# A change to a kernel

A Trainium2 kernel in raw Bass. Each change is traced through the code before it is run; then its result is given, and at the end why.

## The inputs

From the reference program:

~~~python
kernel_name = 'mk_prb_d1_jaxref_r4_63addc'
_drawn_inputs = setup_inputs
def setup_inputs(seed: int=0):
    np.random.seed(seed)
    _w = jnp.asarray
    def _L0_attn_setup():
        import jax, jax.numpy as jnp
        import numpy as np
        N_HEADS = 16
        ROPE_BASE = 10000.0
        def _rope(x):
            B, L, H, Dh = x.shape
            half = Dh // 2
            inv_freq = 1.0 / ROPE_BASE ** (jnp.arange(0, half, dtype=jnp.float32) / half)
            ang = jnp.arange(L, dtype=jnp.float32)[:, None] * inv_freq[None, :]
            cos = jnp.concatenate([jnp.cos(ang), jnp.cos(ang)], axis=-1).astype(x.dtype)
            sin = jnp.concatenate([jnp.sin(ang), jnp.sin(ang)], axis=-1).astype(x.dtype)
            cos = cos[None, :, None, :]
            sin = sin[None, :, None, :]
            x1, x2 = (x[..., :half], x[..., half:])
            rot = jnp.concatenate([-x2, x1], axis=-1)
            return x * cos + rot * sin
        key = jax.random.key(seed)
        k1, k2, k3 = jax.random.split(key, 3)
        B, L, D = (2, 512, 256)
        x = jax.random.normal(k1, (B, L, D), dtype=jnp.float32)
        w_qkv = jax.random.normal(k2, (3 * D, D), dtype=jnp.float32) * D ** (-0.5)
        w_out = jax.random.normal(k3, (D, D), dtype=jnp.float32) * D ** (-0.5)
        return {'x': x, 'w_qkv': w_qkv, 'w_out': w_out}
    _L0_attn_in = _L0_attn_setup()
    def _L0_ffn_setup():
        import jax, jax.numpy as jnp
        import numpy as np
        DIM = 256
        HIDDEN = 768
        SCALE = 1.0 / 127.0
        def _dequant(w_int, dtype):
            return w_int.astype(dtype) * jnp.asarray(SCALE, dtype)
        key = jax.random.key(seed)
        k_x, k_g, k_u, k_d = jax.random.split(key, 4)
        x = jax.random.normal(k_x, (4, 512, DIM), dtype=jnp.float32)
        w_gate = jax.random.randint(k_g, (HIDDEN, DIM), -127, 128, dtype=jnp.int32)
        w_up = jax.random.randint(k_u, (HIDDEN, DIM), -127, 128, dtype=jnp.int32)
        w_down = jax.random.randint(k_d, (DIM, HIDDEN), -127, 128, dtype=jnp.int32)
        return {'x': x, 'w_gate': w_gate, 'w_up': w_up, 'w_down': w_down}
    _L0_ffn_in = _L0_ffn_setup()
    _d = {'L0_attn_x': _L0_attn_in['x'], 'L0_attn_w_qkv': _L0_attn_in['w_qkv'], 'L0_attn_w_out': _L0_attn_in['w_out'], 'L0_ffn_w_gate': _L0_ffn_in['w_gate'], 'L0_ffn_w_up': _L0_ffn_in['w_up'], 'L0_ffn_w_down': _L0_ffn_in['w_down']}
    _x0 = _d['L0_attn_x']
    _d['L0_attn_x'] = jax.random.normal(jax.random.fold_in(jax.random.key(seed), 1), (4, 2048, 256), dtype=_x0.dtype)
    del _x0
    return _d
def setup_inputs(seed=0):
    import zlib
    import numpy as np
    out = dict(_drawn_inputs(seed))
    spreads = {}
    factors = {'L0_attn_w_qkv': 8.0, 'L0_attn_w_out': 8.0}
    for name, (base, spread) in spreads.items():
        noise = np.random.default_rng([zlib.crc32(name.encode()), seed]).standard_normal(out[name].shape)
        drawn = base * np.exp(spread * noise) if base else spread * noise
        out[name] = jnp.asarray(drawn.astype(out[name].dtype))
    for name, factor in factors.items():
        out[name] = (out[name] * factor).astype(out[name].dtype)
    return out
~~~

## The kernel

This version passes the check below. Parts that the changes do not touch are left out, as marked.

~~~python
from contextlib import ExitStack
import concourse.bass as bass
from concourse import mybir
F32 = mybir.dt.float32
BF16 = mybir.dt.bfloat16
F16 = mybir.dt.float16
I32 = mybir.dt.int32
ALU = mybir.AluOpType
ACT = mybir.ActivationFunctionType
AX = mybir.AxisListType
RMAX = bass.bass_isa.ReduceOp.max
P = 128
DH = 16
# ... lines 14 to 23 stand in the diff
UNROLL = SLOTS * TILES
PRODUCTS = [(0, 0), (0, 1), (1, 0)]
EXACT_PRODUCTS = [(0, 0), (1, 0)]
# ... lines 27 to 32 stand in the diff
EXPONENT = 0x7F800000
TWO_EXPONENTS = float(254 << 23)
def layer_program(nc, x, w_qkv, w_out, w_gate, w_up, w_down, cos_tab, sin_tab, ident_in, out, y_dram, qk_dram):
    TOKENS, D = x.shape
    HID = w_gate.shape[0]
    H = D // DH
    KT = D // P
    HT = HID // P
    NT = TOKENS // P
    NBLK = NT // BLK
    HEADS = (TOKENS // (TILES * P)) * H
    SCALE = float(DH) ** -0.5
# ... lines 45 to 48 left out
    keep = ExitStack()
    def sb(stack, name, shape, dt=F32):
        return stack.enter_context(nc.sbuf_tensor(name, shape, dt))
    def sem(name):
        return keep.enter_context(nc.semaphore(name))
    PAIRS = BLK + HT
    PAIR_BANK = [6, 4, 2, 6, 4, 2, 6, 4, 2, 4]
    DOWN_BANK = [6, 7, 2, 3]
    H_BUFS = 4
    PREFIX = 3
# ... lines 59 to 69 stand in the diff
    o0 = 0
    wqkvT = w16[:, :, o0:o0 + KT * 3 * D].rearrange("p a (k e) -> p a k e", k=KT)
# ... lines 72 to 75 left out
    wdT = sb(sa, "wdT", [P, 2, HT, D], F16)
# ... lines 77 to 90 left out
    pow_m = sb(sa, "pow_m", [P, 3])
    inv_m = sb(sa, "inv_m", [P, 3])
    scale_m = sb(sa, "scale_m", [P, 3])
    fix_m = sb(sa, "fix_m", [P, 3])
    cos_t = sb(sa, "cos_t", [P, NT, DH // 2])
    sin_t = sb(sa, "sin_t", [P, NT, DH])
# ... lines 97 to 101 left out
    seed = sb(sa, "seed", [P, BLK], I32)
# ... lines 103 to 105 left out
    xn = sb(sa, "xn", [P, BLK, D])
    xnT = sb(sa, "xnT", [P, 2, KT, BLK * P], F16)
# ... lines 108 to 116 stand in the diff
    y_blk = sb(sa, "y_blk", [P, BLK, D])
    n0 = 0
    nat = {}
    for nm, rows, cols in (("qkv", 3 * D, D), ("o", D, D), ("d", D, HID), ("gi", HID, D), ("ui", HID, D), ("di", D, HID),
                           ("dT", HID, D)):
        n = rows // P * cols
        nat[nm] = v_space[:, n0:n0 + n]
        if nm.endswith("i"):
            nat[nm] = nat[nm].bitcast(I32)
        nat[nm] = nat[nm].rearrange("p (t c) -> p t c", c=cols)
        n0 += n
    n16 = NROW * D // 2
    nat16 = v_space[:, n0:n0 + 2 * n16].bitcast(F16).rearrange("p (a t c) -> p a t c", a=2, c=D)
    n0 += 2 * n16
    wdT32 = nat["dT"]
# ... lines 132 to 147 stand in the diff
    o_blk = sb(sB, "o_blk", [P, 2, BLK, D])
    oT = sb(sB, "oT", [P, 2, KT, BLK * P])
    y_in = sb(sB, "y_in", [P, 2, BLK, D])
    res = sb(sB, "res", [P, 2, BLK, D])
    sB.close()
    psum = keep.enter_context(nc.psum_tensor("psum", [P, 8 * BANK], F32))
    def bank(n, cols=BANK):
        return psum[:, n * BANK:n * BANK + cols]
# ... lines 156 to 158 left out
    wdown_loaded = sem("wdown_loaded")
    wout_loaded = sem("wout_loaded")
# ... lines 161 to 167 stand in the diff
    lo_ready = sem("lo_ready")
    down_ready = sem("down_ready")
# ... lines 170 to 184 left out
    hhi_ready = sem("hhi_ready")
    hlo_ready = sem("hlo_ready")
# ... lines 187 to 195 stand in the diff
    staged_out = sem("staged_out")
    down_full = sem("down_full")
    y_ready = sem("y_ready")
    y_out = sem("y_out")
    b_const = sem("b_const")
    qk_loaded = [sem(f"qk_loaded{s}") for s in range(SLOTS)]
    stab_loaded = sem("stab_loaded")
    s1_full = sem("s1_full")
    s1_used = sem("s1_used")
    s2_full = sem("s2_full")
    s2_used = sem("s2_used")
# ... lines 207 to 210 left out
    stab_step = sem("stab_step")
# ... lines 212 to 250 left out
    def run_steps(eng, step):
        for c in range(PRO):
            step(c, 0)
        if BODIES:
            with eng.Fori(0, BODIES) as i:
                for c in range(PRO, PRO + UNROLL):
# ... lines 257 to 263 stand in the diff
        if n < 2:
            r0, r1 = ((0, 2 * D // P), (2 * D // P, NQ))[n]
# ... lines 266 to 269 left out
    block = keep.enter_context(nc.Block())
    @block.sync
    def _(sp):
        sp.dma_start(ident[:, :], ident_in).then_inc(ident_loaded, 16)
        sp.dma_start(x_ln[:, :, :], x_blocks[0]).then_inc(x_loaded, 16)
        sp.dma_start(nat["qkv"], w_qkv.rearrange("(t p) c -> p t c", p=P)).then_inc(wqkv_loaded, 16)
        sp.dma_start(nat["gi"], w_gate.rearrange("(t p) c -> p t c", p=P)).then_inc(wgate_loaded, 16)
        sp.dma_start(nat["ui"], w_up.rearrange("(t p) c -> p t c", p=P)).then_inc(wup_loaded, 16)
        sp.dma_start(nat["di"], w_down.rearrange("(t p) c -> p t c", p=P)).then_inc(wdown_loaded, 16)
        sp.dma_start(nat["o"], w_out.rearrange("(t p) c -> p t c", p=P)).then_inc(wout_loaded, 16)
        sp.dma_start(cos_t[:, :, :], cos_tab).then_inc(tables_loaded, 16)
        sp.dma_start(sin_t[:, :, :], sin_tab).then_inc(tables_loaded, 16)
        def load_x(k):
            sp.wait_ge(xn_ready, k)
            sp.dma_start(x_ln[:, :, :], x_blocks[k]).then_inc(x_loaded, 16)
        def block_a(k, left):
            if left >= 2:
                load_x(k + 2)
            sp.wait_ge(partsT_saved, BLK * (k + 1))
            for qg in range(2 * KT):
                dst = qk_dram[qg // KT, :, (qg % KT) * P:(qg % KT + 1) * P, bass.ds(k * (BLK * P), BLK * P)]
                sp.dma_start(dst.rearrange("a r n -> r a n"), staged[:, :, qg, :]).then_inc(staged_out, 16)
            sp.wait_ge(y_ready, BLK * (k + 1))
            sp.dma_start(y_blocks[k], y_blk[:, :, :]).then_inc(y_out, 16)
            if left >= 1:
                sp.dma_start(x_res[:, :, :], x_blocks[k + 1]).then_inc(xres_loaded, 16)
        sp.dma_start(x_res[:, :, :], x_blocks[0]).then_inc(xres_loaded, 16)
        load_x(1)
        block_a(0, 2)
        with sp.Fori(1, NBLK - 2) as k:
# ... lines 300 to 302 left out
        sp.wait_ge(staged_out, 16 * N_STAGED * NBLK)
        sp.wait_ge(y_out, 16 * NBLK)
        sp.wait_ge(down_full, BLK * NBLK)
        def load_head(hl, i):
            h = hl + SLOTS * i
            s = hl % SLOTS
# ... lines 309 to 328 stand in the diff
            load_y(0, j)
        for hl in range(SLOTS):
            load_stab(hl, 0)
            load_head(hl + 2, 0)
        with sp.Fori(0, HEADS // SLOTS - 2) as i:
            for hl in range(SLOTS, 2 * SLOTS):
                load_stab(hl, i)
                load_head(hl + 2, i)
        for hl in range(HEADS - SLOTS, HEADS):
            load_stab(hl, 0)
            if hl + 2 < HEADS:
                load_head(hl + 2, 0)
        def store_out(n, j):
            sp.wait_ge(res_ready, 2 * (2 * n + j + 1))
            sp.dma_start(out_blocks[2 * n + j], res[:, j]).then_inc(res_out[j], 16)
# ... lines 344 to 349 left out
        for j in range(2):
            sp.wait_ge(res_out[j], 16 * (NBLK // 2))
    @block.tensor
    def _(pe):
        def turn_x(k, first):
# ... lines 355 to 357 left out
            for c in range(KT):
                for t in range(BLK):
                    mm = pe.transpose(bank(c)[:, t * P:(t + 1) * P], xn[:, t, c * P:(c + 1) * P], ident[:, :])
                mm.then_inc(xT_full, 1)
# ... lines 362 to 367 left out
        for k in range(KT):
            for j in range(D // P):
                n = k * (D // P) + j
                mm = pe.transpose(bank(0)[:, n * P:(n + 1) * P], nat["o"][:, j, k * P:(k + 1) * P], ident[:, :])
        mm.then_inc(wd_full, 1)
        for k in range(HT):
            for j in range(D // P):
# ... lines 375 to 381 stand in the diff
            if grp >= 4:
                pe.wait_ge(wt_saved, grp - 3)
            for j in range(8):
                a, r, c = wt_blocks[8 * grp + j]
                mm = pe.transpose(bank(4 + grp % 4).bitcast(F16)[:, j * P:(j + 1) * P], nat16[:, a, r, c * P:(c + 1) * P],
                                  identh[:, :])
            mm.then_inc(wt_full, 1)
        pe.wait_ge(wt_saved, WG)
        pe.wait_ge(wd_saved, 1 + HT)
        def block_a(k, last, ffn_products):
# ... lines 392 to 405 left out
            for t in range(BLK):
# ... lines 407 to 410 left out
                for dst, e0, e1 in ((bank(a), 0, 2 * D), (bank(a + 1, D), 2 * D, 3 * D)):
                    for c in range(KT):
                        for n, (xp, wp) in enumerate(PRODUCTS):
                            mm = pe.matmul(dst, xnT[:, xp, c, t * P:(t + 1) * P], wqkvT[:, wp, c, e0:e1],
                                           start=(c == 0 and n == 0), stop=(c == KT - 1 and n == 2))
                mm.then_inc(pair_full, 1)
            for j in range(HT):
                a = take_pair(BLK + j)
                for w, dst in ((wgT, a), (wuT, a + 1)):
                    for c in range(KT):
                        for n, (xp, wp) in enumerate(ffn_products):
                            mm = pe.matmul(bank(dst), w[:, wp, c, j * P:(j + 1) * P], xnT[:, xp, c, :],
                                           start=(c == 0 and n == 0), stop=(c == KT - 1 and n == len(ffn_products) - 1))
                mm.then_inc(pair_full, 1)
                if 1 <= j <= BLK:
                    t = j - 1
                    pe.wait_ge(parts_ready, BLK * k + t + 1)
                    if t == 0:
                        pe.wait_ge(xT_saved, KT * (k + 1))
# ... lines 430 to 439 stand in the diff
            def down(t, hidden):
                for j in hidden:
                    for n, (hp, wp) in enumerate(ffn_products):
                        mm = pe.matmul(bank(DOWN_BANK[t], D), hT[:, hp, j, t * P:(t + 1) * P], wdT[:, wp, j, :],
                                       start=(j == 0 and n == 0), stop=(j == HT - 1 and n == len(ffn_products) - 1))
                return mm
            for n in (HT - 2, HT - 1, HT):
# ... lines 447 to 450 left out
                for t in range(PREFIX):
                    mm = down(t, range(HT - 2) if n == HT - 2 else [n - 1])
                    if n == HT:
                        mm.then_inc(down_full, 1)
# ... lines 455 to 462 left out
        lo_bits = pe.value_load(lo_max[0:1, 2, 0:1].bitcast(I32))
        with pe.If(lo_bits == 0):
            blocks_a(EXACT_PRODUCTS)
        with pe.Else():
            blocks_a(PRODUCTS)
        pe.wait_ge(b_const, 5)
        pe.wait_ge(y_ready, BLK * NBLK)
        pe.wait_ge(partsT_saved, BLK * NBLK)
        def turn_o(n, j, first):
            k = 2 * n + j
            pe.wait_ge(c_gathered, k + 1)
# ... lines 474 to 477 left out
            for c in range(KT):
                for t in range(BLK):
                    mm = pe.transpose(bank(2 * j + c)[:, t * P:(t + 1) * P], o_blk[:, j, t, c * P:(c + 1) * P], ident[:, :])
                mm.then_inc(cT_full, 1)
        def project(n, j, first):
# ... lines 483 to 486 left out
            for t in range(BLK):
                for c in range(KT):
                    mm = pe.matmul(psum[:, (4 + 2 * j) * BANK + t * D:(4 + 2 * j) * BANK + (t + 1) * D],
                                   oT[:, j, c, t * P:(t + 1) * P], woT[:, c, :], start=(c == 0), stop=(c == KT - 1))
                if t % 2 == 1:
                    mm.then_inc(proj_full, 1)
# ... lines 493 to 507 stand in the diff
            item = items_before(c)
            def take_bank(item):
                if item >= RING:
                    pe.wait_ge(s2_used, item - RING + 1 + HEAD_ITEMS * SLOTS * i)
                return 4 + item % RING
            if c < N1:
# ... lines 514 to 523 stand in the diff
                pe.wait_ge(acc_saved, h + 1 + SLOTS * i)
                b = take_bank(item)
                for n in range(4):
                    mm = pe.transpose(bank(b)[:, n * P:(n + 1) * P], acc_sb[:, n * P:(n + 1) * P], ident[:, :])
                mm.then_inc(s2_full, 1)
                item += 1
            g2 = c - FIRST2
            for j in range(4):
                if j == 2 and c < N1:
                    max_half(c, i, 1)
# ... lines 534 to 543 stand in the diff
            if 0 <= g3 < N1:
                h, t = divmod(g3, TILES)
                if t == 0:
                    pe.wait_ge(v_ready, h + 1 + SLOTS * i)
                    if h >= 1:
                        pe.wait_ge(acc_saved, h + SLOTS * i)
                pe.wait_ge(s2_used, items_before(c - 1) + extra_items(c - 1) + 4 + HEAD_ITEMS * SLOTS * i)
                for j in range(4):
                    mm = pe.matmul(bank(7)[32 * j:32 * j + 32, :], v_op[:, h % 2, t, :], probs[:, g3 % 2, j * BANK:(j + 1) * BANK],
                                   start=(t == 0), stop=(t == TILES - 1), tile_position=(0, 32 * j))
                mm.then_inc(pv_done, 1)
# ... lines 555 to 558 left out
        pe.wait_ge(s2_used, items_before(STEPS_B))
# ... lines 560 to 570 left out
    def _(act):
        def x_hi(k):
            for c in range(KT):
                act.wait_ge(xT_full, KT * k + c + 1)
                nc.scalar.activation(xnT[:, 0, c, :], bank(c), ACT.Copy, scale=X_SCALE).then_inc(xT_saved, 1)
        x_hi(0)
        act.wait_ge(prep, SCALES_READY)
        for n in range(NSPLIT):
            src, sc, rows = split_unit(n)
            nc.scalar.activation(nat16[:, 0, rows, :], src, ACT.Copy, scale=sc).then_inc(hi_ready, 1)
        act.wait_ge(wd_full, 1)
        nc.scalar.activation(woT[:, :, :].rearrange("p k e -> p (k e)"), bank(0), ACT.Copy).then_inc(wd_saved, 1)
        act.wait_ge(wd_full, 2)
        for j in range(HT):
            nc.scalar.activation(wdT32[:, j, :], psum[:, BANK + j * D:BANK + (j + 1) * D], ACT.Copy,
                                 scale=h_inv[:, j:j + 1]).then_inc(wd_saved, 1)
        w_flat = w16[:, :, :].rearrange("p a n -> p (a n)")
        for grp in range(WG):
            act.wait_ge(wt_full, grp + 1)
            nc.scalar.activation(w_flat[:, grp * 8 * P:(grp + 1) * 8 * P], bank(4 + grp % 4).bitcast(F16),
                                 ACT.Copy).then_inc(wt_saved, 1)
        def h_hi(k, j):
            act.wait_ge(pair_used, PAIRS * k + BLK + j + 1)
            nc.scalar.activation(hT[:, 0, j, :], h32[:, j % H_BUFS, :], ACT.Copy).then_inc(hhi_ready, 1)
        def hi_part(k, t):
            act.wait_ge(qk_ready, BLK * k + t + 1)
            if not (isinstance(k, int) and k == 0):
# ... lines 598 to 605 stand in the diff
                                     scale=gate_fix[:, j:j + 1]).then_inc(silu_ready, 1)
                if 1 <= j <= BLK:
                    t = j - 1
                    if t == 0 and not (isinstance(k, int) and k == 0):
# ... lines 610 to 617 stand in the diff
                    h_hi(k, j)
            if not last:
# ... lines 620 to 623 left out
        block_a(NBLK - 1, True)
        act.wait_ge(down_full, BLK * NBLK)
# ... lines 626 to 631 stand in the diff
                act.wait_ge(s2_full, item + 1 + HEAD_ITEMS * SLOTS * i)
                return 4 + item % RING
            h = head_of(c, SAVE_AT)
            if h is not None:
                act.wait_ge(pv_done, TILES * (h + 1 + SLOTS * i))
                nc.scalar.activation(acc_sb[:, :], bank(7), ACT.Copy).then_inc(acc_saved, 1)
# ... lines 638 to 646 stand in the diff
                if h >= 1:
                    act.wait_ge(o_ready, h + SLOTS * i)
                b = arrived(item)
                nc.scalar.activation(oT_sb[:, :], bank(b), ACT.Copy).then_inc(s2_used, 1)
                item += 1
            g2 = c - FIRST2
            if 0 <= g2 < N1:
                if g2 >= 2:
                    act.wait_ge(pv_done, g2 - 1 + UNROLL * i)
# ... lines 656 to 662 stand in the diff
            k = 2 * n + j
            act.wait_ge(proj_full, 2 * (k - 1))
            for c in range(KT):
                act.wait_ge(cT_full, KT * k + c + 1)
                nc.scalar.activation(oT[:, j, c, :], bank(2 * j + c), ACT.Copy).then_inc(cT_saved, 1)
# ... lines 668 to 670 left out
            for j in range(2):
                save_oT(n, j)
# ... lines 673 to 684 stand in the diff
        pool.wait_ge(mat_reduced, 1)
        nc.gpsimd.partition_all_reduce(down_max[:, 1, :], down_max[:, 0, :], P, RMAX).then_inc(mat_reduced, 1)
        pool.wait_ge(prep, LO_MAX_READY)
        pool.wait_ge(mat_reduced, 2)
        nc.gpsimd.partition_all_reduce(lo_max[:, 2, 0:1], lo_max[:, 1, 0:1], P, RMAX).then_inc(lo_bits_ready, 1)
# ... lines 690 to 701 stand in the diff
            nc.gpsimd.tensor_tensor(hT[:, 1, j, :], h32[:, j % H_BUFS, :], hT[:, 0, j, :], ALU.subtract).then_inc(hlo_ready, 1)
# ... lines 703 to 718 left out
        pool.wait_ge(down_full, BLK * NBLK)
# ... lines 720 to 746 stand in the diff
            split_max(h, False)
    @block.vector
    def _(dve):
# ... lines 750 to 792 left out
        def x_lo(k, c):
            dve.wait_ge(xT_saved, KT * k + c + 1)
            nc.vector.scalar_tensor_tensor(xnT[:, 1, c, :], bank(c), X_SCALE, xnT[:, 0, c, :], ALU.mult,
                                           ALU.subtract).then_inc(xlo_ready, 1)
# ... lines 797 to 802 left out
        def step_done(ins):
            count[0] += 1
            ins.then_inc(prep, 1)
        def wait_prep():
            dve.wait_ge(prep, count[0])
# ... lines 808 to 828 left out
        step_done(nc.vector.tensor_scalar(gate_fix[:, :], pow_gu[:, 0:HT], QUANT_SCALE / (W_SCALE * X_SCALE), None, ALU.mult))
        step_done(nc.vector.tensor_scalar(h_fix[:, :], inv_gu[:, 0:HT], QUANT_SCALE * H_SCALE / (W_SCALE * X_SCALE), None,
                                          ALU.mult))
        step_done(nc.vector.tensor_tensor(pow_prod[:, :], pow_gu[:, 0:HT], pow_gu[:, HT:2 * HT], ALU.mult))
        wait_prep()
        step_done(nc.vector.tensor_scalar(h_inv[:, :], pow_prod[:, :], 1.0 / H_SCALE, None, ALU.mult))
        dve.wait_ge(mat_reduced, 1)
        step_done(nc.vector.tensor_scalar(mat_max[:, 2, :], mat_max[:, 1, :], 1e-30, None, ALU.max))
        wait_prep()
        powers(pow_m[:, 0:2], inv_m[:, 0:2], mat_max[:, 2, :])
# ... lines 839 to 844 stand in the diff
            src, sc, rows = split_unit(n)
            dve.wait_ge(hi_ready, n + 1)
            nc.vector.scalar_tensor_tensor(nat16[:, 1, rows, :], src, sc, nat16[:, 0, rows, :], ALU.mult,
                                           ALU.subtract).then_inc(lo_ready, 1)
        step_done(nc.vector.tensor_reduce(gu_max[:, :], largest[:, NQ:NROW], AX.X, ALU.max))
# ... lines 850 to 857 stand in the diff
        step_done(nc.vector.tensor_scalar(down_max[:, 2, :], down_max[:, 1, :], 1e-30, None, ALU.max))
        wait_prep()
        powers(pow_m[:, 2:3], inv_m[:, 2:3], down_max[:, 2, :])
        wait_prep()
        step_done(nc.vector.tensor_scalar(scale_m[:, 2:3], inv_m[:, 2:3], W_SCALE, None, ALU.mult))
        step_done(nc.vector.tensor_scalar(fix_m[:, 2:3], pow_m[:, 2:3], QUANT_SCALE / W_SCALE, None, ALU.mult))
        wait_prep()
        step_done(nc.vector.tensor_scalar(wdT[:, 0], wdT32, scale_m[:, 2:3], None, ALU.mult))
# ... lines 866 to 873 left out
        def rope(k, t):
            dve.wait_ge(pair_full, PAIRS * k + t + 1)
            if t >= 2 or not (isinstance(k, int) and k == 0):
                dve.wait_ge(qk_ready, BLK * k + t - 1)
            G = 2 * H
            a, b = PAIR_BANK[t], PAIR_BANK[t] + 1
            qk = bank(a).rearrange("p (g s f) -> p g s f", g=G, s=2)
            rc = rot_c[:, t % 2, :].rearrange("p (g s f) -> p g s f", g=G, s=2)
            rsn = rot_s[:, t % 2, :].rearrange("p (g s f) -> p g s f", g=G, s=2)
            tile = k * BLK + t
            HF = DH // 2
            cos = cos_t[:, bass.ds(tile, 1), :].rearrange("p a f -> p (a f)")
            sin = sin_t[:, bass.ds(tile, 1), :].rearrange("p a f -> p (a f)")
            for s in range(2):
                nc.vector.tensor_tensor(rc[:, :, s, :], qk[:, :, s, :], cos.unsqueeze(1).to_broadcast([P, G, HF]), ALU.mult)
            for s in range(2):
                ins = nc.vector.tensor_tensor(rsn[:, :, s, :], qk[:, :, 1 - s, :],
                                              sin[:, s * HF:(s + 1) * HF].unsqueeze(1).to_broadcast([P, G, HF]), ALU.mult)
# ... lines 892 to 912 stand in the diff
            if j >= H_BUFS:
                dve.wait_ge(hlo_ready, HT * k + j - H_BUFS + 1)
            elif not (isinstance(k, int) and k == 0):
                dve.wait_ge(hlo_ready, HT * k)
            nc.vector.scalar_tensor_tensor(h32[:, j % H_BUFS, :], bank(PAIR_BANK[BLK + j] + 1), h_fix[:, j:j + 1], silu[:, j % 2, :],
                                           ALU.mult, ALU.mult).then_inc(pair_used, 1)
        def add_x(k, t):
            dve.wait_ge(down_full, BLK * k + t + 1)
            if t == 0:
                dve.wait_ge(xres_loaded, 16 * (k + 1))
                if not (isinstance(k, int) and k == 0):
                    dve.wait_ge(y_out, 16 * k)
# ... lines 925 to 940 stand in the diff
                for r in range(3):
# ... lines 942 to 950 left out
            nc.vector.tensor_tensor(hT[:, 1, HT - 1, :], h32[:, (HT - 1) % H_BUFS, :], hT[:, 0, HT - 1, :],
                                    ALU.subtract).then_inc(hlo_ready, 1)
# ... lines 953 to 969 left out
        with dve.Fori(1, NBLK - 2) as k:
            block_a(k, 2)
        block_a(NBLK - 2, 1)
        block_a(NBLK - 1, 0)
        dve.wait_ge(b_const, 5)
        def gather(n, j, first):
            k = 2 * n + j
            if not first:
                dve.wait_ge(cT_full, KT * (k - 1))
            nc.vector.tensor_scalar(o_blk[:, j, :, :], o_all[:, bass.ds(k * BLK, BLK), :, :].rearrange("p t h d -> p t (h d)"),
                                    1.0, None, ALU.mult).then_inc(c_gathered, 1)
        def add_y(n, j, first):
# ... lines 982 to 985 left out
            for u in range(2):
                dve.wait_ge(proj_full, 2 * k + u + 1)
                nc.vector.tensor_tensor(res[:, j, 2 * u:2 * u + 2, :], bank(4 + 2 * j + u).rearrange("p (t d) -> p t d", t=2),
                                        y_in[:, j, 2 * u:2 * u + 2, :], ALU.add).then_inc(res_ready, 1)
        def save_first():
            for j in range(2):
                for c in range(KT):
                    dve.wait_ge(cT_full, KT * j + c + 1)
                    nc.vector.tensor_scalar(oT[:, j, c, :], bank(2 * j + c), 1.0, None, ALU.mult).then_inc(cT_saved, 1)
        def step(c, i):
            hl, t = divmod(c, TILES)
            h = head_of(c, TILES)
# ... lines 998 to 1004 stand in the diff
                if h >= 2:
                    dve.wait_ge(pv_done, TILES * (h - 1 + SLOTS * i))
                hh = h + SLOTS * i
                src = v_all[:, bass.ds(sequence_of(hh) * TILES, TILES), bass.ds(hh & (H - 1), 1), :].rearrange("p t a d -> p t (a d)")
                nc.vector.tensor_scalar(v_op[:, h % 2, :, 0:DH], src, 1.0, None, ALU.mult).then_inc(v_ready, 1)
            h = head_of(c, NORM_AT)
            if h is not None:
                g = TILES * h + TURN_AT
                dve.wait_ge(s2_used, items_before(g) + 1 + HEAD_ITEMS * SLOTS * i)
                turned = oT_sb[:, :].rearrange("p (n j d) -> p j n d", n=4, j=4)
                if h >= 1:
                    dve.wait_ge(o_ready, h + SLOTS * i)
                nc.vector.reciprocal(inv_sum[:, :, :], turned[:, :, :, DH]).then_inc(sum_inv, 1)
                dve.wait_ge(sum_inv, h + 1 + SLOTS * i)
                hh = h + SLOTS * i
                dst = o_all[:, bass.ds(sequence_of(hh) * TILES, TILES), bass.ds(hh & (H - 1), 1), :].rearrange(
                    "p (j n) a d -> p j n (a d)", j=4)
                nc.vector.tensor_tensor(dst, turned[:, :, :, 0:DH], inv_sum[:, :, :].unsqueeze(3).to_broadcast([P, 4, 4, DH]),
                                        ALU.mult).then_inc(o_ready, 1)
            if c < N1:
                for half in range(2):
                    dve.wait_ge(s1_full, 2 * c + half + 1 + 2 * UNROLL * i)
# ... lines 1027 to 1044 left out
    keep.close()
def kernel(**inputs):
    import numpy as np
    import concourse.bacc as bacc
    from concourse.bass_utils import run_bass_kernel_spmd
    xs = np.ascontiguousarray(inputs["L0_attn_x"])
    nb, L, D = xs.shape
    n_tok = nb * L
    half = DH // 2
# ... lines 1054 to 1059 stand in the diff
        "in_x": xs.reshape(n_tok, D),
        "in_w_qkv": np.ascontiguousarray(inputs["L0_attn_w_qkv"]),
        "in_w_out": np.ascontiguousarray(inputs["L0_attn_w_out"]),
        "in_w_gate": np.ascontiguousarray(inputs["L0_ffn_w_gate"]),
        "in_w_up": np.ascontiguousarray(inputs["L0_ffn_w_up"]),
        "in_w_down": np.ascontiguousarray(inputs["L0_ffn_w_down"]),
        "in_cos": np.ascontiguousarray(cos),
        "in_sin": np.ascontiguousarray(sin),
        "in_ident": np.eye(P, dtype=np.float32),
    }
    nc = bacc.Bacc("TRN2", target_bir_lowering=False, num_devices=1)
# ... lines 1071 to 1077 stand in the diff
~~~

## The check

Each version is built for the chip and then run in the instruction-level simulator with its race detector on. The run must end, and the outputs must be finite and agree with the reference within bounds. A version can fail by a data race, a semaphore race, a deadlock, NaN or inf, wrong values, a read of memory that it has not written, or a refusal by the build. The simulator fills memory that was never written with NaN and refuses most reads of bytes that still belong to an earlier tile.

## Change 1, to the kernel above

~~~diff
--- before.py
+++ after.py
@@ -14,10 +14,14 @@
 BANK = 512
 TILES = 16
 BLK = 4
-PARTS = 3
-Q_PART = [0, 1, 2, 0, 1, 0]
-K_PART = [0, 0, 0, 1, 1, 2]
+PARTS = 2
+Q_PART = [0, 1, 0]
+K_PART = [0, 0, 1]
 ROWS = len(Q_PART) * DH
+HALF = 64
+STAB_PARTS = 3
+STAB_STEPS = 5
+QK_LOADS = 2 * (2 + 2)
 SLOTS = 4
 LAG = 3
 RING = 3
@@ -27,6 +31,8 @@
 EPS = 1e-5
 QUANT_SCALE = 1.0 / 127.0
 X_SCALE = 2.0 ** 11
+QK_SCALE = 2.0 ** 3
+STAB_ONE = 2.0 ** 15
 W_SCALE = 2.0 ** 13
 H_SCALE = 2.0 ** 10
 EXACT_INT = 2.0 ** 11
@@ -59,11 +65,11 @@
     LN_STEPS = 5 + 3 * 4
     N_STAGED = 2 * KT
     ident = sb(keep, "ident", [P, P])
-    ident16 = sb(keep, "ident16", [P, P], BF16)
     identh = sb(keep, "identh", [P, P], F16)
     v_space = sb(keep, "v_space", [P, max(NT * D, (3 * D * D + D * D + 5 * HID * D + (3 * D + 2 * HID) * D) // P)])
     v_all = v_space[:, 0:NT * D].rearrange("p (t h d) -> p t h d", h=H, d=DH)
     woT = sb(keep, "woT", [P, KT, D])
+    exp_scale = sb(keep, "exp_scale", [P, 2])
     sa = ExitStack()
     WCOLS = 3 * KT * D + 2 * KT * HID
     w16 = sb(sa, "w16", [P, 2, WCOLS], F16)
@@ -108,9 +114,8 @@
     rot_c = sb(sa, "rot_c", [P, 2, 2 * D])
     rot_s = sb(sa, "rot_s", [P, 2, 2 * D])
     qk_rot = sb(sa, "qk_rot", [P, BLK, 2 * D])
-    qk_rem = sb(sa, "qk_rem", [P, 2, 2 * D])
-    parts = sb(sa, "parts", [P, BLK, PARTS, 2 * D], BF16)
-    staged = sb(sa, "staged", [P, PARTS, 2 * KT, BLK * P], BF16)
+    parts = sb(sa, "parts", [P, BLK, PARTS, 2 * D], F16)
+    staged = sb(sa, "staged", [P, PARTS, 2 * KT, BLK * P], F16)
     silu = sb(sa, "silu", [P, 2, BANK])
     h32 = sb(sa, "h32", [P, H_BUFS, BANK])
     hT = sb(sa, "hT", [P, 2, HT, BLK * P], F16)
@@ -132,16 +137,16 @@
     sa.close()
     sB = ExitStack()
     o_all = v_all
-    q_op = sb(sB, "q_op", [P, SLOTS, TILES * P], BF16)
-    k_op = sb(sB, "k_op", [P, SLOTS, TILES * P], BF16)
+    q_op = sb(sB, "q_op", [P, SLOTS, TILES * P], F16)
+    k_op = sb(sB, "k_op", [P, SLOTS, TILES * P], F16)
     probs = sb(sB, "probs", [P, 2, TILES * P])
     v_op = sb(sB, "v_op", [P, 2, TILES, 32])
     row_max = sb(sB, "row_max", [P, 2, TILES, 2])
     neg_max = sb(sB, "neg_max", [P, TILES])
     neg_rem = sb(sB, "neg_rem", [P, TILES])
-    zero = sb(sB, "zero", [P, TILES])
-    stab = sb(sB, "stab", [P, P // TILES, TILES], BF16)
-    stabT = sb(sB, "stabT", [PARTS * TILES, P], BF16)
+    neg_unit = sb(sB, "neg_unit", [P, TILES])
+    stab = sb(sB, "stab", [P, P // TILES, TILES], F16)
+    stabT = sb(sB, "stabT", [STAB_PARTS * TILES, P], F16)
     acc_sb = sb(sB, "acc_sb", [P, BANK])
     oT_sb = sb(sB, "oT_sb", [P, BANK])
     inv_sum = sb(sB, "inv_sum", [P, 4, 4])
@@ -161,7 +166,7 @@
     down_float = sem("down_float")
     ident_loaded = sem("ident_loaded")
     tables_loaded = sem("tables_loaded")
-    ident16_ready = sem("ident16_ready")
+    identh_ready = sem("identh_ready")
     prep = sem("prep")
     mat_reduced = sem("mat_reduced")
     hi_ready = sem("hi_ready")
@@ -187,9 +192,6 @@
     rope_ready = sem("rope_ready")
     qk_ready = sem("qk_ready")
     part_hi = sem("part_hi")
-    part_hi_v = sem("part_hi_v")
-    rem_ready = sem("rem_ready")
-    part_mid = sem("part_mid")
     parts_ready = sem("parts_ready")
     partsT_full = sem("partsT_full")
     partsT_saved = sem("partsT_saved")
@@ -257,7 +259,7 @@
                     step(c, i)
         for c in range(PRO + UNROLL * BODIES, STEPS_B):
             step(c, 0)
-    MAT_MAX_READY, SCALES_READY, DOWN_SPLIT, LO_MAX_READY = 5, 18, 29, 31
+    MAT_MAX_READY, SCALES_READY, DOWN_SPLIT, LO_MAX_READY = 5, 20, 29, 31
     NQ = 3 * D // P
     NSPLIT = 2 + 2 * HT
     def split_unit(n):
@@ -309,20 +311,21 @@
             head = (h & (H - 1)) * DH
             tok = sequence_of(h) * (TILES * P)
             src = qk_dram[:, :, bass.ds(head, DH), bass.ds(tok, TILES * P)]
-            r = 0
-            for n in (3, 2, 1):
-                sp.dma_start(q_op[r * DH:(r + n) * DH, s, :], src[0, 0:n]).then_inc(qk_loaded[s], 16)
-                r += n
-            for r in range(len(K_PART)):
-                sp.dma_start(k_op[r * DH:(r + 1) * DH, s, :], src[1, K_PART[r]]).then_inc(qk_loaded[s], 16)
+            for r in (0, HALF):
+                sp.dma_start(q_op[r:r + 2 * DH, s, :], src[0, 0:2]).then_inc(qk_loaded[s], 16)
+                sp.dma_start(k_op[r:r + DH, s, :], src[1, 0]).then_inc(qk_loaded[s], 16)
+                sp.dma_start(q_op[r + 2 * DH:r + 3 * DH, s, :], src[0, 0]).then_inc(qk_loaded[s], 16)
+                sp.dma_start(k_op[r + DH:r + 3 * DH, s, :], src[1, 0:2]).then_inc(qk_loaded[s], 16)
         def load_stab(hl, i):
             h = hl + SLOTS * i
             g = TILES * hl + STAB_AT
             sp.wait_ge(s2_used, items_before(g) + 1 + HEAD_ITEMS * SLOTS * i)
-            dst = q_op[ROWS:ROWS + PARTS, hl % SLOTS, :].rearrange("a (t n) -> a t n", t=TILES)
-            sp.dma_start(dst, stabT[:, :]).then_inc(stab_loaded, 16)
+            for r in (0, HALF):
+                dst = q_op[r + ROWS:r + ROWS + STAB_PARTS, hl % SLOTS, :].rearrange("a (t n) -> a t n", t=TILES)
+                sp.dma_start(dst, stabT[:, :]).then_inc(stab_loaded, 16)
         def load_y(n, j):
             sp.dma_start(y_in[:, j], y_blocks[2 * n + j]).then_inc(yin_loaded[j], 16)
+        sp.wait_ge(b_const, 5)
         load_head(0, 0)
         load_head(1, 0)
         for j in range(2):
@@ -375,7 +378,7 @@
                 n = k * (D // P) + j
                 mm = pe.transpose(psum[:, BANK + n * P:BANK + (n + 1) * P], nat["d"][:, j, k * P:(k + 1) * P], ident[:, :])
         mm.then_inc(wd_full, 1)
-        pe.wait_ge(ident16_ready, 2)
+        pe.wait_ge(identh_ready, 1)
         pe.wait_ge(hi_ready, NSPLIT)
         pe.wait_ge(lo_ready, NSPLIT)
         for grp in range(WG):
@@ -430,10 +433,10 @@
                         pe.wait_ge(xlo_ready, KT * (k + 1))
                     else:
                         pe.wait_ge(partsT_saved, BLK * k + t)
-                    turned = psum[:, 0:2 * BANK].bitcast(BF16)
+                    turned = bank(0).bitcast(F16)
                     for n in range(PARTS * 2 * KT):
                         a, qg = divmod(n, 2 * KT)
-                        mm = pe.transpose(turned[:, n * P:(n + 1) * P], parts[:, t, a, qg * P:(qg + 1) * P], ident16[:, :])
+                        mm = pe.transpose(turned[:, n * P:(n + 1) * P], parts[:, t, a, qg * P:(qg + 1) * P], identh[:, :])
                     mm.then_inc(partsT_full, 1)
             if not last:
                 turn_x(k + 1, False)
@@ -493,15 +496,15 @@
         def max_half(c, i, half):
             hl, t = divmod(c, TILES)
             if t == 0 and half == 0:
-                nd = 16 * (3 + len(K_PART))
-                pe.wait_ge(qk_loaded[hl % SLOTS], nd * (hl // SLOTS + 1 + i))
+                pe.wait_ge(qk_loaded[hl % SLOTS], 16 * QK_LOADS * (hl // SLOTS + 1 + i))
             n = 2 * c + half
             if n >= 2:
                 pe.wait_ge(s1_used, n - 1 + 2 * UNROLL * i)
             s = hl % SLOTS
             for j in range(2):
                 cols = (2 * half + j) * BANK
-                mm = pe.matmul(bank(2 * half + j), q_op[0:ROWS, s, t * P:(t + 1) * P], k_op[0:ROWS, s, cols:cols + BANK],
+                r = HALF * j
+                mm = pe.matmul(bank(2 * half + j), q_op[r:r + ROWS, s, t * P:(t + 1) * P], k_op[r:r + ROWS, s, cols:cols + BANK],
                                start=True, stop=True)
             mm.then_inc(s1_full, 1)
         def step(c, i):
@@ -514,10 +517,10 @@
                 max_half(c, i, 0)
             h = head_of(c, STAB_AT)
             if h is not None:
-                pe.wait_ge(stab_step, 4 * (h + 1 + SLOTS * i))
+                pe.wait_ge(stab_step, STAB_STEPS * (h + 1 + SLOTS * i))
                 b = take_bank(item)
-                pe.transpose(bank(b).bitcast(BF16)[:, 0:P], stab[:, :, :].rearrange("p a t -> p (a t)"),
-                             ident16[:, :]).then_inc(s2_full, 1)
+                pe.transpose(bank(b).bitcast(F16)[:, 0:P], stab[:, :, :].rearrange("p a t -> p (a t)"),
+                             identh[:, :]).then_inc(s2_full, 1)
                 item += 1
             h = head_of(c, TURN_AT)
             if h is not None:
@@ -534,10 +537,11 @@
                 if 0 <= g2 < N1:
                     h, t = divmod(g2, TILES)
                     if t == 0 and j == 0:
-                        pe.wait_ge(stab_loaded, 16 * (h + 1 + SLOTS * i))
+                        pe.wait_ge(stab_loaded, 32 * (h + 1 + SLOTS * i))
                     b = take_bank(item)
-                    pe.matmul(bank(b), k_op[0:ROWS + PARTS, h % SLOTS, t * P:(t + 1) * P],
-                              q_op[0:ROWS + PARTS, h % SLOTS, j * BANK:(j + 1) * BANK],
+                    r = HALF * (j % 2)
+                    e = r + ROWS + STAB_PARTS
+                    pe.matmul(bank(b), k_op[r:e, h % SLOTS, t * P:(t + 1) * P], q_op[r:e, h % SLOTS, j * BANK:(j + 1) * BANK],
                               start=True, stop=True).then_inc(s2_full, 1)
                     item += 1
             g3 = g2 - 1
@@ -598,8 +602,8 @@
                 act.wait_ge(partsT_full, BLK * k)
             nc.scalar.activation(parts[:, t, 0, :], qk_rot[:, t, :], ACT.Copy).then_inc(part_hi, 1)
         def block_a(k, last):
-            hi_part(k, 0)
-            hi_part(k, 1)
+            for t in range(BLK):
+                hi_part(k, t)
             for j in range(HT):
                 act.wait_ge(pair_full, PAIRS * k + BLK + j + 1)
                 nc.scalar.activation(silu[:, j % 2, :], bank(PAIR_BANK[BLK + j]), ACT.Silu,
@@ -610,8 +614,7 @@
                         act.wait_ge(staged_out, 16 * N_STAGED * k)
                     act.wait_ge(partsT_full, BLK * k + t + 1)
                     nc.scalar.activation(staged[:, :, :, t * P:(t + 1) * P],
-                                         psum[:, 0:2 * BANK].bitcast(BF16)[:, 0:PARTS * 2 * KT * P].rearrange(
-                                             "p (a q n) -> p a q n", a=PARTS, q=2 * KT),
+                                         bank(0).bitcast(F16).rearrange("p (a q n) -> p a q n", a=PARTS, q=2 * KT),
                                          ACT.Copy).then_inc(partsT_saved, 1)
                     h_hi(k, j - 1)
                 if j >= BLK:
@@ -626,6 +629,9 @@
         act.wait_ge(y_ready, BLK * NBLK)
         act.wait_ge(y_out, 16 * NBLK)
         act.wait_ge(staged_out, 16 * N_STAGED * NBLK)
+        act.wait_ge(prep, SCALES_READY)
+        to_score = act.alloc_register("to_score")
+        act.reg_load(to_score, exp_scale[0:1, 1:2])
         def step(c, i):
             item = items_before(c)
             def arrived(item):
@@ -638,9 +644,9 @@
             h = head_of(c, STAB_AT)
             if h is not None:
                 if h >= 1:
-                    act.wait_ge(stab_loaded, 16 * (h + SLOTS * i))
+                    act.wait_ge(stab_loaded, 32 * (h + SLOTS * i))
                 b = arrived(item)
-                nc.scalar.activation(stabT[:, :], bank(b).bitcast(BF16)[0:PARTS * TILES, 0:P], ACT.Copy).then_inc(s2_used, 1)
+                nc.scalar.activation(stabT[:, :], bank(b).bitcast(F16)[0:STAB_PARTS * TILES, 0:P], ACT.Copy).then_inc(s2_used, 1)
                 item += 1
             h = head_of(c, TURN_AT)
             if h is not None:
@@ -656,7 +662,7 @@
                 for j in range(4):
                     b = arrived(item)
                     nc.scalar.activation(probs[:, g2 % 2, j * BANK:(j + 1) * BANK], bank(b), ACT.Exp,
-                                         scale=SCALE).then_inc(s2_used, 1)
+                                         scale=to_score).then_inc(s2_used, 1)
                     item += 1
         run_steps(act, step)
         def save_oT(n, j):
@@ -673,12 +679,11 @@
     @block.gpsimd
     def _(pool):
         pool.wait_ge(ident_loaded, 16)
-        nc.gpsimd.tensor_copy(ident16[:, :], ident[:, :]).then_inc(ident16_ready, 1)
-        nc.gpsimd.tensor_copy(identh[:, :], ident[:, :]).then_inc(ident16_ready, 1)
+        nc.gpsimd.tensor_copy(identh[:, :], ident[:, :]).then_inc(identh_ready, 1)
         pool.wait_ge(wdown_loaded, 16)
         nc.gpsimd.tensor_copy(nat["d"], nat["di"]).then_inc(down_float, 1)
         pool.wait_ge(prep, MAT_MAX_READY)
-        pool.wait_ge(ident16_ready, 2)
+        pool.wait_ge(identh_ready, 1)
         pool.wait_ge(down_float, 1)
         nc.gpsimd.partition_all_reduce(mat_max[:, 1, :], mat_max[:, 0, :], P, RMAX).then_inc(mat_reduced, 1)
         pool.wait_ge(down_ready, 1)
@@ -690,12 +695,12 @@
         def qk_sum(k, t):
             pool.wait_ge(rope_ready, BLK * k + t + 1)
             if not (isinstance(k, int) and k == 0):
-                pool.wait_ge(rem_ready, BLK * (k - 1) + t + 1)
+                pool.wait_ge(parts_ready, BLK * (k - 1) + t + 1)
             nc.gpsimd.tensor_tensor(qk_rot[:, t, :], rot_c[:, t % 2, :], rot_s[:, t % 2, :],
                                     ALU.add).then_inc(qk_ready, 1)
         def lo_part(k, t):
-            pool.wait_ge(part_mid, BLK * k + t + 1)
-            nc.gpsimd.tensor_tensor(parts[:, t, 2, :], qk_rem[:, t % 2, :], parts[:, t, 1, :],
+            pool.wait_ge(part_hi, BLK * k + t + 1)
+            nc.gpsimd.tensor_tensor(parts[:, t, 1, :], qk_rot[:, t, :], parts[:, t, 0, :],
                                     ALU.subtract).then_inc(parts_ready, 1)
         def h_lo(k, j):
             pool.wait_ge(hhi_ready, HT * k + j + 1)
@@ -720,27 +725,25 @@
         pool.wait_ge(y_ready, BLK * NBLK)
         pool.wait_ge(y_out, 16 * NBLK)
         pool.wait_ge(staged_out, 16 * N_STAGED * NBLK)
-        nc.gpsimd.memset(k_op[ROWS:ROWS + 32, :, :], 1.0).then_inc(b_const, 1)
-        pool.wait_ge(b_const, 1)
+        for r in (32, HALF + 32):
+            nc.gpsimd.memset(k_op[r:r + 32, :, :], STAB_ONE).then_inc(b_const, 1)
         nc.gpsimd.memset(v_op[:, :, :, DH:DH + 1], 1.0).then_inc(b_const, 1)
-        pool.wait_ge(b_const, 2)
         nc.gpsimd.memset(v_op[:, :, :, DH + 1:32], 0.0).then_inc(b_const, 1)
-        pool.wait_ge(b_const, 3)
         nc.gpsimd.memset(stab[:, :, :], 0.0).then_inc(b_const, 1)
-        pool.wait_ge(b_const, 4)
-        nc.gpsimd.memset(zero[:, :], 0.0).then_inc(b_const, 1)
         pool.wait_ge(b_const, 5)
         def split_max(h, first):
-            n = 4 * h
+            n = STAB_STEPS * h
             pool.wait_ge(max_ready, h + 1)
+            nc.gpsimd.tensor_scalar(neg_unit[:, :], neg_max[:, :], 1.0 / STAB_ONE, None, ALU.mult).then_inc(stab_step, 1)
             if not first:
-                pool.wait_ge(stab_loaded, 16 * h)
-            nc.gpsimd.tensor_tensor(stab[:, 0, :], neg_max[:, :], zero[:, :], ALU.add).then_inc(stab_step, 1)
+                pool.wait_ge(stab_loaded, 32 * h)
             pool.wait_ge(stab_step, n + 1)
-            nc.gpsimd.tensor_tensor(neg_rem[:, :], neg_max[:, :], stab[:, 0, :], ALU.subtract).then_inc(stab_step, 1)
+            nc.gpsimd.tensor_copy(stab[:, 0, :], neg_unit[:, :]).then_inc(stab_step, 1)
             pool.wait_ge(stab_step, n + 2)
-            nc.gpsimd.tensor_tensor(stab[:, 1, :], neg_rem[:, :], zero[:, :], ALU.add).then_inc(stab_step, 1)
+            nc.gpsimd.tensor_tensor(neg_rem[:, :], neg_unit[:, :], stab[:, 0, :], ALU.subtract).then_inc(stab_step, 1)
             pool.wait_ge(stab_step, n + 3)
+            nc.gpsimd.tensor_copy(stab[:, 1, :], neg_rem[:, :]).then_inc(stab_step, 1)
+            pool.wait_ge(stab_step, n + 4)
             nc.gpsimd.tensor_tensor(stab[:, 2, :], neg_rem[:, :], stab[:, 1, :], ALU.subtract).then_inc(stab_step, 1)
         split_max(0, True)
         with pool.Fori(1, HEADS) as h:
@@ -839,6 +842,9 @@
         wait_prep()
         step_done(nc.vector.tensor_scalar(scale_m[:, 0:2], inv_m[:, 0:2], W_SCALE, None, ALU.mult))
         step_done(nc.vector.tensor_scalar(fix_m[:, 0:2], pow_m[:, 0:2], 1.0 / (W_SCALE * X_SCALE), None, ALU.mult))
+        step_done(nc.vector.tensor_scalar(exp_scale[:, 0:1], pow_m[:, 0:1], SCALE / QK_SCALE ** 2, None, ALU.mult))
+        wait_prep()
+        step_done(nc.vector.tensor_tensor(exp_scale[:, 1:2], exp_scale[:, 0:1], pow_m[:, 0:1], ALU.mult))
         assert count[0] == SCALES_READY, count
         wait_prep()
         for n in range(NSPLIT):
@@ -850,8 +856,6 @@
         wait_prep()
         step_done(nc.vector.tensor_scalar(lo_max[:, 0, 0:1], gu_max[:, :], EXACT_INT, 0.0, ALU.subtract, ALU.max))
         dve.wait_ge(tables_loaded, 32)
-        step_done(nc.vector.tensor_scalar(cos_t[:, :, :], cos_t[:, :, :], fix_m[:, 0:1], None, ALU.mult))
-        step_done(nc.vector.tensor_scalar(sin_t[:, :, :], sin_t[:, :, :], fix_m[:, 0:1], None, ALU.mult))
         dve.wait_ge(wd_saved, 1 + HT)
         nc.vector.tensor_reduce(down_max[:, 0, :], wdT32, AX.XY, ALU.max, apply_absolute_value=True).then_inc(down_ready, 1)
         dve.wait_ge(mat_reduced, 2)
@@ -892,21 +896,6 @@
             ins.then_inc(rope_ready, 1)
             nc.vector.tensor_scalar(v_all[:, bass.ds(tile, 1), :, :].rearrange("p a h d -> p (a h d)"), bank(b, D), fix_m[:, 1:2],
                                     None, ALU.mult).then_inc(pair_used, 1)
-        def mid_part(k, t):
-            if t < 2:
-                dve.wait_ge(part_hi, 2 * k + t + 1)
-            else:
-                dve.wait_ge(qk_ready, BLK * k + t + 1)
-                if not (isinstance(k, int) and k == 0):
-                    dve.wait_ge(partsT_full, BLK * k)
-                nc.vector.tensor_copy(parts[:, t, 0, :], qk_rot[:, t, :]).then_inc(part_hi_v, 1)
-                dve.wait_ge(part_hi_v, 2 * k + t - 1)
-            if t >= 2 or not (isinstance(k, int) and k == 0):
-                dve.wait_ge(parts_ready, BLK * k + t - 1)
-            nc.vector.tensor_tensor(qk_rem[:, t % 2, :], qk_rot[:, t, :], parts[:, t, 0, :],
-                                    ALU.subtract).then_inc(rem_ready, 1)
-            dve.wait_ge(rem_ready, BLK * k + t + 1)
-            nc.vector.tensor_copy(parts[:, t, 1, :], qk_rem[:, t % 2, :]).then_inc(part_mid, 1)
         def gate_up(k, j):
             dve.wait_ge(silu_ready, HT * k + j + 1)
             dve.wait_ge(pair_full, PAIRS * k + BLK + j + 1)
@@ -925,16 +914,10 @@
             nc.vector.scalar_tensor_tensor(y_blk[:, t, :], bank(DOWN_BANK[t], D), fix_m[:, 2:3], x_res[:, t, :], ALU.mult,
                                            ALU.add).then_inc(y_ready, 1)
         def block_a(k, left):
-            rope(k, 0)
-            rope(k, 1)
-            mid_part(k, 0)
-            rope(k, 2)
-            mid_part(k, 1)
-            rope(k, 3)
+            for t in range(BLK):
+                rope(k, t)
             gate_up(k, 0)
-            mid_part(k, 2)
             gate_up(k, 1)
-            mid_part(k, 3)
             if isinstance(k, int) and k == 0:
                 row_stats(1)
                 ln_seed(1)
@@ -998,7 +981,7 @@
             if h is not None:
                 dve.wait_ge(s1_used, 2 * TILES * (h + 1 + SLOTS * i))
                 if h >= 1:
-                    dve.wait_ge(stab_step, 4 * (h + SLOTS * i))
+                    dve.wait_ge(stab_step, STAB_STEPS * (h + SLOTS * i))
                 nc.vector.tensor_reduce(neg_max[:, :], row_max[:, h % 2, :, :], AX.X, ALU.max, negate=True).then_inc(max_ready, 1)
             h = head_of(c, VCOPY_AT)
             if h is not None:
@@ -1054,6 +1037,8 @@
     inv_freq = (np.float32(1.0) / np.power(np.float32(10000.0), np.arange(half, dtype=np.float32) / np.float32(half))).astype(np.float32)
     ang = np.arange(L, dtype=np.float32)[:, None] * inv_freq[None, :]
     cos, sin = np.cos(ang).astype(np.float32), np.sin(ang).astype(np.float32)
+    unit = np.float32(QK_SCALE / (X_SCALE * W_SCALE))
+    cos, sin = cos * unit, sin * unit
     cos = np.tile(cos, (nb, 1)).reshape(n_tok // P, P, half).transpose(1, 0, 2)
     sin = np.tile(np.concatenate([-sin, sin], axis=1), (nb, 1)).reshape(n_tok // P, P, DH).transpose(1, 0, 2)
     arrays = {
@@ -1071,7 +1056,7 @@
     ins = [nc.dram_tensor(n, a.shape, mybir.dt.from_np(a.dtype), kind="ExternalInput").ap() for n, a in arrays.items()]
     out = nc.dram_tensor("out_y", (n_tok, D), F32, kind="ExternalOutput").ap()
     y_dram = nc.dram_tensor("y_dram", (n_tok, D), F32, kind="Internal").ap()
-    qk_dram = nc.dram_tensor("qk_dram", (2, PARTS, D, n_tok), BF16, kind="Internal").ap()
+    qk_dram = nc.dram_tensor("qk_dram", (2, PARTS, D, n_tok), F16, kind="Internal").ap()
     layer_program(nc, *ins, out, y_dram, qk_dram)
     r = run_bass_kernel_spmd(nc, [arrays], core_ids=[0])
     return r.results[0]["out_y"].reshape(nb, L, D)
~~~

### Trace

1. Hunks in order.
   - Constants: PARTS 3→2, ROWS 96→48, HALF=64, STAB_PARTS=3, STAB_STEPS=5, QK_LOADS=8, QK_SCALE=8, STAB_ONE=32768.
   - Buffers: `ident16` and `qk_rem` go; `exp_scale` arrives in `keep`; `parts`, `staged`, `q_op`, `k_op`, `stab`, `stabT`, `qk_dram` become F16; `zero` becomes `neg_unit`.
   - Semaphores: `identh_ready` replaces `ident16_ready`; `part_hi_v`, `rem_ready`, `part_mid` go; SCALES_READY 18→20.
   - SP: eight loads per head, two stab DMAs, a new `b_const` wait.
   - PE: parts transposes use bank 0 only; score matmuls use row halves 0 and 64.
   - ACT: four `hi_part` calls up front; the Exp scale comes from a register.
   - Pool: `lo_part`, the memsets and `split_max` rewritten.
   - DVE: `exp_scale` steps added, cos/sin scaling and `mid_part` removed.
   - Host: `unit` is folded into cos and sin.

2. Do the `prep` counts still match? Two steps join before `assert count[0] == SCALES_READY`, so 18→20. Two (cos, sin) leave before DOWN_SPLIT, so 29 and 31 stand. `exp_scale[:, 1:2]` reads column 0 after `wait_prep()`, and `pow_m` was already read by the steps above it. ACT waits `prep, SCALES_READY` before `reg_load`. `exp_scale` is in `keep`, so phase B does not reuse its bytes.

3. Scaling. PSUM q is q·X_SCALE·W_SCALE/pow. The tables carry 8/(X_SCALE·W_SCALE), giving 8q/pow. A score is 64qk/pow², and the Exp scale is SCALE/64·pow². These agree. The weights have std 0.5 and a maximum above 2, so scaled q is tens to a few hundred, inside fp16. Scores stay at tens of thousands; divided by 32768 they are near 1, and STAB_ONE = 2^15 is exact in fp16. The third stab piece falls among fp16 subnormals, an error near 2^-25·2^15 = 2^-10 score units, times roughly 0.016. Two parts and three products lose about 2^-22 relative. That is small for a softmax.

4. Are q and k rows paired? q rows 0–31 are parts 0,1 and rows 32–47 part 0; k rows 0–15 are part 0 and rows 16–47 parts 0,1. This gives (0,0), (1,0), (0,1). The same is written at 64. Eight DMAs add 128, and PE waits `16 * QK_LOADS * (...)`.

5. Could the STAB_ONE memset overwrite loaded k rows? It covers rows 32–63 and 96–127, and loads write 32–47 and 96–111. SP now has `sp.wait_ge(b_const, 5)` before `load_head(0, 0)`. The increments are 2 (k_op) + 1 + 1 (v_op) + 1 (stab) = 5. The removed waits between memsets separated disjoint writes, and nobody waits on a partial count. Rows 48–50 and 112–114 keep 32768, and `q_op` there comes from `load_stab`. Pass two reads r:r+51, all written.

6. Phase B bytes reuse phase A bytes at shifted addresses: `k_op` spans the tail of `w16`, `wdT` and tables. Pool waits `down_full`, `y_ready`, `y_out`, `staged_out` before its memset, and PE finishes its weight reads before the last `down_full`. SP's loads follow `b_const`. The final rope reads precede the final `y_ready` in DVE's chain.

7. `split_max`, h=0: scale→1, copy→2, subtract→3, copy→4, subtract→5, each wait using the preceding count. h=1: can the early `neg_unit` write hit an unfinished read? DVE issues `neg_max` for head 1 only after `stab_step` ≥ 5, so `max_ready` 2 implies all of head 0 is done, and count 6 can only be the new scale. `stab` itself is rewritten after `stab_loaded` 32, behind the transpose. Middle head 5: n=25, PE waits 30. Last head obeys the same formula.

8. `stab_loaded` gains 32 per head. Could head 1's DMA fill head 0's count? ACT writes `stabT` for head 1 only after `stab_loaded` ≥ 32, and SP's next `load_stab` waits for that `s2_used`. No overlap. PE waits 32*(h+1).

9. Parts path. Pool `lo_part` waits `part_hi` 4k+t+1, then reads `qk_rot` and `parts[:, t, 0]`. PE waits `parts_ready`, which carries `part_hi` transitively. Reuse of `parts` slot 1: `hi_part` waited `partsT_full` 4k, carried by `part_hi`. Reuse of `qk_rot`: `qk_sum` waits `parts_ready` 4(k-1)+t+1, which covers both readers. Reuse of `rot_c`: rope(t≥2) waits `qk_ready` 4k+t-1; for k=1, t=0 that is 3, the sum of tile 2.

10. Deadlock from four `hi_part` calls before the first Silu? `hi_part(3)` needs `qk_sum(3)`, hence rope(3), which DVE now runs before `gate_up(0)`. rope(3) needs pair 3, which needs `pair_used` from rope(0). Pool's call order is in lines left out; a cycle would need `h_lo(0)` ahead of `qk_sum(3)`, and no printed line shows that.

11. Transposes: 2·4 = 8 blocks × 128 fp16 = 2048 bytes, exactly bank 0. ACT's view is 1024 = 2·4·128. Later tiles wait `partsT_saved`; tile 0 waits `xT_saved` and `xlo_ready`. The identity is F16 like the input, ready by `identh_ready` 1. The output is the input dtype, as the Trainium skill's PSUM page says transposes write, and every pair is word-aligned.

12. Row tiles. Operands start at 0 or 64 with 48 or 51 rows, within halves. The PSUM page warns that two row tiles must not write one bank at once. In `max_half` j=0 goes to bank 2·half and j=1 to the next bank; reuse waits `s1_used`. In pass two each item takes its own ring bank among 4–6, guarded by `s2_used`. One increment on the second matmul suffices because, per the TensorE page, matmuls complete in program order.

13. Slot reuse: `load_head(hl+2)` overwrites slot of head hl-2 after `load_stab(hl)`'s `s2_used` wait; that item position is unchanged by the diff, though the lag constants are in unseen lines.

14. Is `scale=to_score` legal? The ScalarE page names immediates and [128,1] pointers, and the register holds fp32 bits loaded from partition 0, equal on all partitions after the all-reduce. The Trainium skill does not say whether the builder takes a register here. No printed line refuses it.

15. SBUF shrinks: `qk_rem` 4096 B, `parts` and `staged` 4096 B each, `ident16` 256 B; `exp_scale` adds 8 B. `neg_unit` replaces `zero` at equal size.

16. Weighing: no ordering or value fault was found. The riskiest new accesses are the `k_op` memset over load rows, closed by `sp.wait_ge(b_const, 5)`, and the register scale, ordered by `act.wait_ge(prep, SCALES_READY)`. Residual doubt lies with the register operand and Pool's unseen call order. The forecast is that the version should pass.

Verdict before the run: it passes the check (chance of passing: 77 in 100).

### Result

The version was refused by the build.

~~~text
AssertionError: regs_load/values_load source must be int, got in_.dtype = float32. HW TENSOR_LOAD bitcasts raw bytes into an untyped register; a float source would be bit-reinterpreted as int and is almost certainly a bug — tensor_copy to an int tile first.
  line 1060, in kernel: layer_program(nc, *ins, out, y_dram, qk_dram)
  line 574, in layer_program: @block.scalar
  line 634, in _: act.reg_load(to_score, exp_scale[0:1, 1:2])
~~~

## Trying a fix

The message refuses a register load whose source dtype is float32, because the load copies raw bytes into an untyped register. Its line 634 is `act.reg_load(to_score, exp_scale[0:1, 1:2])`, added by the change. `exp_scale` is made by `sb` without a dtype, so it is F32. The other printed register load, `pe.value_load`, already reads through `.bitcast(I32)`. A repair must give Exp the float SCALE/64·pow². A bitcast would meet the assertion but leave open how ACTIVATE reads those bits. The Trainium skill's page "ScalarE: Activation LUTs" names a [128,1] pointer as scale, and the kernel's Silu uses one in `gate_fix[:, j:j+1]`. `exp_scale[:, 1:2]` holds the product on all 128 partitions, so the Exp can read it directly and the register goes.

~~~diff
--- before.py
+++ after.py
@@ -631,6 +631,4 @@
         act.wait_ge(staged_out, 16 * N_STAGED * NBLK)
         act.wait_ge(prep, SCALES_READY)
-        to_score = act.alloc_register("to_score")
-        act.reg_load(to_score, exp_scale[0:1, 1:2])
         def step(c, i):
             item = items_before(c)
@@ -663,5 +661,5 @@
                     b = arrived(item)
                     nc.scalar.activation(probs[:, g2 % 2, j * BANK:(j + 1) * BANK], bank(b), ACT.Exp,
-                                         scale=to_score).then_inc(s2_used, 1)
+                                         scale=exp_scale[:, 1:2]).then_inc(s2_used, 1)
                     item += 1
         run_steps(act, step)
~~~

No float register load remains, and the Exp scale has a form already used in this kernel. `act.wait_ge(prep, SCALES_READY)` stays and orders the read after step 20, which writes column 1. `exp_scale` lies in `keep`, so phase B leaves it whole. No count or space total moves. The remaining risk is a second fault, since the build stopped before the Pool and DVE blocks and nothing was simulated. A pass is likely. Chance of passing: 82 in 100.

The patched version failed with a data race.

~~~text
RaceCondition: Serialization hazard (Pool instruction with Q7 core 0 writing SBUF partitions 32-47 then Pool instruction with Q7 core 2 writing SBUF partitions 32-47): the earlier instruction is Pool instruction #220 and engine Pool is only synchronized with Pool instructions through #219 when the current instruction issues; two Q7 cores both reading, or both writing, the same 16 SBUF partitions at the same time can corrupt data and hang the Pool engine (seen on trn2 hardware). Make the Pool engine wait for the earlier instruction's completion before it issues the current one.
Earlier instruction:
I-7884 :  PL Memset wait:S[staged_out]>=1024 out=[dt.float16@k_op_set+262144:[[8192, 32], [1, 8192]]] mode=Const constant=30720  update:S[b_const]++1
Current instruction:
I-7886 :  PL Memset out=[dt.float32@v_op_set+16:[[1024, 128], [32, 32]]] mode=Const constant=1065353216  update:S[b_const]++1
~~~

### A second try, on top of the first

The build now passes: the register fault is gone, and an ordering fault that it hid shows. The earlier instruction is the `k_op` memset at r=32, the current one the `v_op` memset of column DH. Q7 cores are counted from an operand's start partition, so core 0 serves partitions 32-47 in the first and core 2 in the second. The r=96 memset has the same conflict: cores 0 and 1 against 6 and 7. Disjoint bytes do not help. The change removed the wait after the `k_op` memset. A repair must complete both `k_op` memsets before `v_op` starts; their increments make `b_const` 2. The two `k_op` memsets share no partitions, and the `v_op` and `stab` memsets all start at 0, so one wait between these groups is enough.

~~~diff
--- before.py
+++ after.py
@@ -726,4 +726,5 @@
         for r in (32, HALF + 32):
             nc.gpsimd.memset(k_op[r:r + 32, :, :], STAB_ONE).then_inc(b_const, 1)
+        pool.wait_ge(b_const, 2)
         nc.gpsimd.memset(v_op[:, :, :, DH:DH + 1], 1.0).then_inc(b_const, 1)
         nc.gpsimd.memset(v_op[:, :, :, DH + 1:32], 0.0).then_inc(b_const, 1)
~~~

Only the two `k_op` memsets can bring `b_const` to 2, since the three later increments come after the new wait. Both Pool conflicts close, and the total of 5 that SP, PE and DVE await is unchanged. The wait cannot deadlock, as its increments come from instructions already issued. What remains is a fault later in phase B, such as the new row tiles, the `split_max` steps or fp16 values; none is seen in the printed lines. Chance of passing: 84 in 100.

The patched version passed the check.

The run confirms that the two patches together pass; the patched version was not run on a chip. The pointer scale cures the fault for the check and gives up the register. The wait cures the core conflict: both `k_op` memsets need it. It gives up their overlap with the `v_op` memset, which the kernel before the change did not have either. No run tested the wait alone. The printed lines show no other place to mend.

## Why change 1 failed

The rule that decides the build comes from the message: a register load takes an int source. Before the change the Exp took the immediate `scale=SCALE`, so no register was filled from a float tile for it.

The second fault has its own rule. The cores of a Pool compute instruction are counted from the start partition of its operand: the message has core 0 write partitions 32-47 in the memset at 32, and core 2 write them in the memset at 0. Pool instructions in sequence are not a barrier between cores, as the Trainium skill's GPSIMD page states. Two instructions with different start partitions can therefore put two cores on the same 16 partitions, whatever bytes they touch. Where both read or both write those partitions, they need a wait or an explicit drain between them. Before the change `k_op` was set from `ROWS`, then 96, and `pool.wait_ge(b_const, 1)` stood between that memset and the `v_op` memset.

On a chip. The build refuses this version, so no program exists and nothing reaches a chip.

The trace in hindsight. Step 14 went wrong. It asked whether `scale=to_score` is legal and noted that the register holds fp32 bits, but it tested the consumer and not the load that fills the register. It closed with "No printed line refuses it." The line `pe.value_load(lo_max[0:1, 2, 0:1].bitcast(I32))` should have raised the question. Step 2 also named the `reg_load` and checked only its ordering.

Step 5 went wrong too. It let the removed waits go because they "separated disjoint writes", which is a test of bytes. The memsets at 32 and 96 start elsewhere than the `v_op` memset at 0, and the test needed was which core serves which partitions. Step 16 then said that no ordering fault was found.

Step 3's error near 2^-10 score units holds: half of fp16's subnormal step 2^-24, times 2^15. Step 5's sum of 5 for `b_const` and step 7's `stab_step` counts hold as well.

To carry over. When a change adds a load from a tile into a register, compare the dtype of the source as the load reads it with how the kernel's existing `value_load` or `reg_load` sources are typed; a float source is refused there, whatever the consumer expects, while the kernel's `value_load` reads its float tile through an int32 view. When a change removes a wait between two Pool instructions, compare their start partitions as well as their bytes: different starts can put two cores on the same 16 partitions.
